# A change to a kernel

A Trainium2 kernel in raw Bass. Each change is traced through the code before it is run; then its result is given, and at the end why.

## The inputs

The reference program's inputs, by name, type and shape:

~~~text
x: float32 [4, 256, 256]
ctx_512: float32 [4, 256, 64]
g_xattn: float32 [1]
g_ffn: float32 [1]
L0_xattn_W0: float32 [8, 64, 32]
L0_xattn_a_self0: float32 [8, 32]
L0_xattn_a_neigh0: float32 [8, 32]
L0_xattn_b0: float32 [8, 32]
L0_xattn_W1: float32 [8, 256, 32]
L0_xattn_a_self1: float32 [8, 32]
L0_xattn_a_neigh1: float32 [8, 32]
L0_xattn_b1: float32 [8, 32]
L0_ffn_router_w: float32 [16, 256]
L0_ffn_router_bias: float32 [16]
L0_ffn_Wu: float32 [16, 256, 128]
L0_ffn_Wg: float32 [16, 256, 128]
L0_ffn_Wd: float32 [16, 128, 256]
L0_ffn_Su: float32 [1, 256, 256]
L0_ffn_Sg: float32 [1, 256, 256]
L0_ffn_Sd: float32 [1, 256, 256]
~~~

## The kernel

This version passes the check below. Parts that the changes do not touch are left out, as marked.

~~~python
from contextlib import ExitStack
import concourse.bass as bass
from concourse import mybir
F32 = mybir.dt.float32
F32R = mybir.dt.float32r
U32 = mybir.dt.uint32
I32 = mybir.dt.int32
ALU = mybir.AluOpType
ACT = mybir.ActivationFunctionType
AX = mybir.AxisListType
P = 128
HEADS, F_OUT = 8, 32
# ... lines 13 to 17 left out
EXPERTS, SHARED = 16, 2
STEPS = EXPERTS + SHARED
PAIRS = HEADS // 2
TOP = 2
# ... lines 22 to 28 stand in the diff
def flamingo_block(nc, x, ctx_t, gates, w0, w1, a_self, a_neigh, b0, b1, router_t, router_bias,
                   wu, wg, su, sg, wd, sd, out):
    B, N, D = x.shape
    T = N // P
    C = D // P
    HF = HEADS * F_OUT
    HO = F_OUT + 1
    F_IN = ctx_t.shape[1]
    LAYERS = 2
    NU = len(UNITS)
# ... lines 39 to 45 stand in the diff
    x_view = x.rearrange("g (t p) d -> g p t d", p=P)
    out_view = out.rearrange("g (t p) d -> g p t d", p=P)
    y_view = [y_tok[Y_SLOTS * P + k * TOKENS:Y_SLOTS * P + (k + 1) * TOKENS, :].rearrange(
        "(g t p) d -> g p t d", g=B, p=P) for k in range(TOP)]
    with ExitStack() as ctx:
# ... lines 51 to 54 left out
        def sem(name):
            return ctx.enter_context(nc.semaphore(name))
        ident = sb("ident", [P, P])
        pick = sb("pick", [P, 3, HEADS])
        earlier = sb("earlier", [P, P], F32R)
        ones = sb("ones", [P, P], F32R)
        first_row = sb("first_row", [P, EXPERTS])
        fills = sb("fills", [P, N // P * B])
# ... lines 63 to 69 left out
        sel_row = sb("sel_row", [P, HEADS, P], F32R)
        r_mask = sb("r_mask", [P, 2])
        kind = sb("kind", [P, 3])
        of_head = sb("of_head", [P, HEADS])
# ... lines 74 to 80 left out
        w_score = sb("w_score", [P, C, HEADS])
# ... lines 82 to 92 left out
        up_hi = sb("up_hi", [P, STEPS, 2, C * P], F32R)
        up_lo = sb("up_lo", [P, STEPS, 2, C * P], F32R)
        down_w = sb("down_w", [P, STEPS, D])
# ... lines 96 to 121 left out
        pv_t = sb("pv_t", [P, PAIRS, N])
# ... lines 123 to 127 left out
        n_var = sb("n_var", [P, B, T])
        n_rstd = sb("n_rstd", [P, B, T])
        x_hat = sb("x_hat", [P, 2, TOP, T, RW])
        x_hi = sb("x_hi", [P, B, C, N], F32R)
        x_lo = sb("x_lo", [P, B, C, N], F32R)
# ... lines 133 to 138 left out
        onehot = sb("onehot", [P, B, TOP, T, EXPERTS])
        both_hot = sb("both_hot", [P, T, EXPERTS], F32R)
        seen = sb("seen", [P, B + 1, EXPERTS], F32R)
# ... lines 142 to 148 left out
        pos_f = sb("pos_f", [P, B, TOP, T])
        pos = sb("pos", [P, B, TOP, T], U32)
# ... lines 151 to 159 left out
        table = sb("table", [P, 2])
        table_i = sb("table_i", [1, 2, TILES + 1], I32)
# ... lines 162 to 167 left out
        y_sb = pv_t
        y_got = [t[:].rearrange("p a c n -> p (a c n)").rearrange("p (a t d) -> p a t d", a=B, t=T)
                 for t in (prob, mask_t)]
        ps_edge = [psum(f"ps_edge{i}", [P, 2, N]) for i in range(2)]
        ps_rows = psum("ps_rows", [P, 2, N])
        ps_feat = psum("ps_feat", [P, C, HF])
# ... lines 174 to 180 stand in the diff
        x_landed = [sem(f"x{a}_landed") for a in range(B)]
        ctx_landed = [sem(f"ctx{a}_landed") for a in range(B)]
# ... lines 183 to 185 left out
        up_landed = [sem(f"up_landed{i}") for i in range(STEPS // LOT)]
        down_landed = sem("down_landed")
# ... lines 188 to 192 left out
        up_hi_ready, up_ready = sem("up_hi_ready"), sem("up_ready")
# ... lines 194 to 199 left out
        rows_exp, rows_r_ready, rows_t_ready = sem("rows_exp"), sem("rows_r_ready"), sem("rows_t_ready")
        rows_q_ready, t_ps, t_nat_ready = sem("rows_q_ready"), sem("t_ps"), sem("t_nat_ready")
# ... lines 202 to 208 stand in the diff
        x2_ready, n_var_ready, n_rstd_ready = sem("x2_ready"), sem("n_var_ready"), sem("n_rstd_ready")
        xhat_ready, xhat_turned, xhat_copied = sem("xhat_ready"), sem("xhat_turned"), sem("xhat_copied")
        hi_ready, lo_ready = sem("hi_ready"), sem("lo_ready")
        logits_ready, rexp_in, rexp_out = sem("logits_ready"), sem("rexp_in"), sem("rexp_out")
        hot_ready, ranks_ready, pos_ready = sem("hot_ready"), sem("ranks_ready"), sem("pos_ready")
        scattered = [sem(f"scattered{a}") for a in range(B)]
        table_ready = sem("table_ready")
        table_turned, table_i_ready = sem("table_turned"), sem("table_i_ready")
# ... lines 217 to 222 left out
        ht_done, hto_done, y_done, y_ready = sem("ht_done"), sem("hto_done"), sem("y_done"), sem("y_ready")
        y_row_ready = sem("y_row_ready")
        y_landed = [[sem(f"y_landed{k}{g}") for g in range(B)] for k in range(TOP)]
        rows_out = sem("rows_out")
        block = ctx.enter_context(nc.Block())
        W = B * C * N
        clears = ((EXPERTS * TOKENS + P) * RW + P * W - 1) // (P * W)
        def unit(k):
            return UNITS[k] if 0 <= k < NU else (None, None)
        def graph_after(k, layer):
# ... lines 233 to 239 stand in the diff
                sp.dma_start(x_res[:, a], x_view[a]).then_inc(x_landed[a], 16)
                sp.dma_start(xc_t[0:F_IN, a, :], ctx_t[a]).then_inc(ctx_landed[a], 16)
# ... lines 242 to 262 left out
            def load_up(n):
                first = n * LOT
                if first >= RAW_SLOTS:
                    sp.wait_ge(up_ready, first - RAW_SLOTS + LOT)
                for k, (routed, shared) in enumerate(((wu, su), (wg, sg))):
                    slot = first % RAW_SLOTS
                    r = max(0, min(LOT, EXPERTS - first))
                    sp.dma_start(up_raw[:, slot:slot + r, k, :], routed[:, first:first + r, :]
                                 ).then_inc(up_landed[n], 16)
                    if r < LOT:
                        sp.dma_start(up_raw[:, slot + r:slot + LOT, k, :], shared).then_inc(up_landed[n], 16)
            for n in range(RAW_SLOTS // LOT):
# ... lines 275 to 278 left out
            for n in range(RAW_SLOTS // LOT, STEPS // LOT):
                load_up(n)
            sp.dma_start(down_w[:, 0:EXPERTS, :], wd).then_inc(down_landed, 16)
            sp.dma_start(down_w[:, EXPERTS:STEPS, :], sd).then_inc(down_landed, 16)
            sp.wait_ge(table_i_ready, 1)
            x_of = [None]
            def load_tile(j):
                if j % 8 == 0:
                    x_of[0] = nc.values_load_multi_w_load_instructions(
                        table_i[0:1, 1, j:min(j + 8, TILES)], engines=[mybir.EngineType.SP], min_val=0,
                        max_val=EXPERTS * TOKENS, skip_runtime_bounds_check_because="tables() makes no larger row")[1]
                if j >= X_SLOTS:
                    sp.wait_ge(y_row_ready, j - X_SLOTS + 1)
                    sp.wait_ge(y_ready, j - X_SLOTS + 1)
# ... lines 293 to 298 left out
            for i in range(Y_SLOTS):
                sp.wait_ge(y_sent[i], 16 * len(range(i, TILES, Y_SLOTS)))
# ... lines 301 to 305 left out
            sp.wait_ge(out_stored, 16 * B)
        @block.gpsimd
        def _(pool):
# ... lines 309 to 313 left out
            pool.memset(ident[:], 0.0).then_inc(pool_const, 1)
# ... lines 315 to 319 left out
            pool.memset(ones[:].bitcast(F32), 1.0).then_inc(const_ready, 1)
            pool.memset(seen[:, 0].bitcast(F32), 0.0).then_inc(const_ready, 1)
# ... lines 322 to 330 left out
            def mask_scale(a):
# ... lines 332 to 341 left out
            def rows_split(k):
                pool.wait_ge(rows_exp, k + 1)
                if k >= 2:
                    pool.wait_ge(edge_ready, PAIRS * (k - 1))
                pool.tensor_tensor(rows_r[:, k % 2], rows_e[:], rows_h[:].bitcast(F32), ALU.subtract
                                   ).then_inc(rows_r_ready, 1)
            def scale_features(k):
                i = UNITS[k][1]
                pool.wait_ge(raw_ready, k + 1)
                raw = feat_raw[:].rearrange("p c (h o) -> p c h o", h=HEADS)
# ... lines 352 to 356 left out
                if k >= 2:
                    pool.wait_ge(pv_done, PAIRS * (k - 1))
                weight = feat[:, k % 2, :, :, F_OUT:HO]
                pool.tensor_tensor(feat[:, k % 2, :, :, 0:F_OUT], raw,
                                   weight.to_broadcast([P, C, HEADS, F_OUT]), ALU.mult
                                   ).then_inc(feat_ready, 1)
            def norm_rstd(a):
                pool.wait_ge(n_var_ready, a + 1)
                pool.tensor_tensor(n_rstd[:, a], n_var[:, a], minus_half[:], ALU.pow).then_inc(n_rstd_ready, 1)
            def low_part(e):
                pool.wait_ge(up_hi_ready, e + 1)
                pool.tensor_tensor(up_lo[:, e], up_raw[:, e % RAW_SLOTS], up_hi[:, e].bitcast(F32),
                                   ALU.subtract).then_inc(up_ready, 1)
            def router_constants():
                pool.affine_select(out=earlier_f, in_=earlier_f, compare_op=ALU.is_gt, fill=0.0, base=0,
                                   pattern=[[1, P]], channel_multiplier=-1).then_inc(router_const, 1)
                pool.affine_select(out=upto[:], in_=upto[:], compare_op=ALU.is_ge, fill=0.0, base=0,
                                   pattern=[[1, EXPERTS], [-1, EXPERTS]], channel_multiplier=0
                                   ).then_inc(router_const, 1)
                for tile, pattern, base, along in (
                        (first_row, [[TOKENS, EXPERTS]], 0, 0), (fills, [[P, N // P * B]], 0, 0),
                        (tile_no, [[0, 1]], 0, 1), (tile_row, [[0, 1]], 0, P), (spare, [[P, Y_SLOTS]], 0, 1),
                        (tok, [[TOKENS, TOP], [P, T]], Y_SLOTS * P, 1)):
                    pool.iota(tile[:], pattern=pattern, base=base, channel_multiplier=along,
# ... lines 381 to 383 left out
            def scatter(a):
                pool.wait_ge(pos_ready, a + 1)
                pool.wait_ge(xhat_copied, a + 1)
                if a == 0:
                    pool.wait_ge(zeroed, 16 * clears)
                for t in range(T):
                    for k in range(TOP):
                        pool.indirect_dma_start(
                            x_rows[:], bass.IndirectOffsetOnAxis(pos[:, a, k, t:t + 1], 0), x_hat[:, a % 2, k, t, :], None
                        ).then_inc(scattered[a], 16)
            def send(j):
                pool.wait_ge(y_row_ready, j + 1)
                pool.wait_ge(y_ready, j + 1)
# ... lines 397 to 416 stand in the diff
        def _(act):
# ... lines 418 to 431 left out
            def evict_features(k):
                act.wait_ge(feat_ps, k + 1)
                if k:
                    act.wait_ge(feat_ready, k)
                act.activation(feat_raw[:], ps_feat[:], ACT.Copy).then_inc(raw_ready, 1)
            def evict_t(k):
                act.wait_ge(t_ps, k + 1)
                if k >= 2:
                    act.wait_ge(p_done, HEADS * (k - 1))
# ... lines 441 to 453 stand in the diff
                if turned:
                    act.wait_ge(z_turned, turned)
                if k - turned:
                    act.wait_ge(x2_ready, k - turned)
                act.activation(att[:], z[:], ACT.Exp).then_inc(elu_exp, 1)
                act.wait_ge(elu_exp, k + 1)
                act.activation(z[:], z[:], ACT.Relu).then_inc(elu_act, 1)
            def evict_h1(a):
                act.wait_ge(z_turned, a + 1)
                if a >= 2:
                    act.wait_ge(feat_ps, SLOT[(a - 2, 1)] + 1)
                act.activation(h1_t[:, a % 2].rearrange("p c n -> p (c n)"), ps_mix, ACT.Copy, bias=-1.0
                               ).then_inc(h1_ready, 1)
            def mask_exp(a):
                act.wait_ge(m_scale_ready, a + 1)
                if a:
                    act.wait_ge(mask_turned, a)
                for t in range(T):
                    last = act.activation(mask[:, t], x_less[:, t], ACT.Exp, scale=m_scale[:, a, t:t + 1])
                last.then_inc(mask_ready, 1)
            def take_gate(a):
                act.wait_ge(m_scale_ready, a + 1)
                act.activation(x_res[:, a].rearrange("p t d -> p (t d)"), x_res[:, a].rearrange("p t d -> p (t d)"),
                               ACT.Identity, bias=less_gate[:, 0:1]).then_inc(xg_ready, 1)
            def high_part(e):
                act.wait_ge(up_landed[e // LOT], 32 if (e // LOT + 1) * LOT <= EXPERTS else 64)
                act.activation(up_hi[:, e].rearrange("p k f -> p (k f)"),
                               up_raw[:, e % RAW_SLOTS].rearrange("p k f -> p (k f)"), ACT.Copy
                               ).then_inc(up_hi_ready, 1)
            def evict_mask(a):
                act.wait_ge(mask_turned, a + 1)
                act.activation(mask_t[:, a].rearrange("p c n -> p (c n)"), ps_mix, ACT.Copy
                               ).then_inc(mask_t_ready, 1)
            def high(a):
                act.wait_ge(xhat_turned, a + 1)
                if a == 0:
                    act.wait_ge(zeroed, 16 * clears)
                act.activation(x_hi[:, a].rearrange("p c n -> p (c n)"), ps_mix, ACT.Copy
                               ).then_inc(hi_ready, 1)
            def copy_hat(a):
                act.wait_ge(xhat_ready, a + 1)
                if a >= 2:
                    act.wait_ge(scattered[a - 2], 16 * TOP * T)
                act.activation(x_hat[:, a % 2, 1, :, 0:D], x_hat[:, a % 2, 0, :, 0:D], ACT.Copy
                               ).then_inc(xhat_copied, 1)
            def route_exp(a):
                act.wait_ge(rexp_in, a + 1)
# ... lines 501 to 530 stand in the diff
                    act.wait_ge(ug_read, s - 1)
                act.activation(th[:, s % 2], ps_edge[s % 2][:, 0, :], ACT.Tanh, scale=0.5).then_inc(tanh_done, 1)
            def tile_high(j):
# ... lines 534 to 536 left out
                act.activation(xt_hi[:, j % 2], ps_xt[j % 2], ACT.Copy).then_inc(hi_done, 1)
# ... lines 538 to 542 left out
            def tile_ht(j):
# ... lines 544 to 546 left out
                act.activation(ht_r[:, j % 2], ps_ht[j % 2], ACT.Copy).then_inc(hto_done, 1)
            def tile_y(j):
# ... lines 549 to 551 left out
                act.activation(y_sb[:, j % Y_SLOTS], ps_y[j % 2], ACT.Copy,
                               scale=x_in[:, j % X_SLOTS, D + 1:D + 2]).then_inc(y_ready, 1)
# ... lines 554 to 556 left out
            act.wait_ge(gate_ready, 2)
# ... lines 558 to 567 stand in the diff
                    tile_high(j + 1)
                if j < TILES:
                    tile_tanh(j)
                if 0 <= j - 1 < TILES:
                    tile_ht(j - 1)
                if 0 <= j - 2 < TILES:
                    tile_y(j - 2)
            for s in range(EARLY, SHARED_STEPS):
                gate_tanh(s)
            for i in range(Y_SLOTS):
                act.wait_ge(y_sent[i], 16 * len(range(i, TILES, Y_SLOTS)))
            for g in range(B):
                act.dma_start(y_got[1][:, g], y_view[1][g]).then_inc(y_landed[1][g], 16)
        @block.vector
        def _(dve):
# ... lines 583 to 591 left out
            def row_masks():
                dve.wait_ge(const_ready, 7)
                cols = ident[:].rearrange("p (g q) -> p g q", g=GROUPS)
                rows = cols[:, :, 0:8].rearrange("p g (v j) -> p g v j", j=4)
                for j in range(3):
                    mark(dve.tensor_reduce(kind[:, j:j + 1], rows[:, :, :, j], AX.XY, ALU.add))
                mark(dve.tensor_tensor(of_head[:], pick[:, 0, :], pick[:, 1, :], ALU.add))
                settle()
                mark(dve.tensor_copy(sel_row[:], of_head[:].unsqueeze(2).to_broadcast([P, HEADS, P])))
# ... lines 601 to 650 left out
            def row_biases(k):
# ... lines 652 to 664 left out
            def feature_weights(k):
                dve.wait_ge(t_nat_ready, k + 1)
                if k >= 2:
                    dve.wait_ge(pv_done, PAIRS * (k - 1))
                dve.tensor_tensor(feat[:, k % 2, :, :, F_OUT], t_nat[:, k % 2, :, 1, :], t_nat[:, k % 2, :, 2, :],
                                  ALU.max).then_inc(weight_ready, 1)
            def edge(k, h):
# ... lines 672 to 677 left out
                if n >= 4:
                    dve.wait_ge(pv_done, n // 2 - 1)
# ... lines 680 to 684 left out
            def normalise(k):
                dve.wait_ge(pv_turned, k + 1)
                pv = ps_nat[:].rearrange("p t (h o) -> p t h o", h=HEADS)
                link(dve.reciprocal(inv_sum[:].unsqueeze(3), pv[:, :, :, F_OUT:HO]))
                if k:
                    dve.wait_ge(elu_sum, k)
                dve.tensor_tensor(z[:].rearrange("p t (h o) -> p t h o", h=HEADS), pv[:, :, :, 0:F_OUT],
                                  inv_sum[:].unsqueeze(3).to_broadcast([P, T, HEADS, F_OUT]), ALU.mult
                                  ).then_inc(z_done, 1)
            def add_elu(k):
                a, i = UNITS[k]
                dve.wait_ge(elu_act, k + 1)
                dve.scalar_tensor_tensor(att[:], att[:], 1.0, z[:], ALU.min, ALU.add).then_inc(elu_sum, 1)
                if i == 1:
                    dve.wait_ge(elu_sum, k + 1)
                    dve.wait_ge(xg_ready, a + 1)
                    dve.scalar_tensor_tensor(x_res[:, a], att[:], gate[:, 0:1], x_res[:, a],
                                             ALU.mult, ALU.add).then_inc(x2_ready, 1)
            def norm_stats(a):
                dve.wait_ge(x2_ready, a + 1)
                moments(x_res[:, a], n_var[:, a], n_var_ready)
            def hat(a):
# ... lines 707 to 715 left out
            def low(a):
                dve.wait_ge(hi_ready, a + 1)
                dve.tensor_tensor(x_lo[:, a].rearrange("p c n -> p (c n)"), ps_mix,
                                  x_hi[:, a].rearrange("p c n -> p (c n)").bitcast(F32),
                                  ALU.subtract).then_inc(lo_ready, 1)
            def router_weights():
                dve.wait_ge(router_landed, 32)
# ... lines 723 to 729 stand in the diff
                                       ALU.add))
                dve.tensor_tensor(r_exp[:], logits, logit_max[:].unsqueeze(2).to_broadcast([P, T, EXPERTS]),
                                  ALU.subtract).then_inc(rexp_in, 1)
            def top_two(a):
                for t in range(T):
                    mark(dve.max(top8[:, t], biased[:, t]))
                settle()
                for t in range(T):
                    mark(dve.max_index(top_at[:, t], top8[:, t], biased[:, t]))
                settle()
                link(dve.tensor_copy(top_at_f[:], top_at[:]))
            def hot(a):
# ... lines 742 to 750 left out
                link(dve.tensor_tensor(seen[:, a + 1], seen[:, a].bitcast(F32), both_hot[:, 0].bitcast(F32), ALU.add))
                dve.tensor_tensor(seen[:, a + 1], seen[:, a + 1].bitcast(F32), both_hot[:, 1].bitcast(F32), ALU.add
                                  ).then_inc(hot_ready, 1)
            def weigh(a):
                dve.wait_ge(rexp_out, a + 1)
                link(dve.tensor_tensor(weighed[:], onehot[:, a],
                                       r_exp[:].unsqueeze(1).to_broadcast([P, TOP, T, EXPERTS]), ALU.mult))
                link(dve.tensor_reduce(r_top[:], weighed[:], AX.X, ALU.add))
                link(dve.tensor_tensor(r_sum[:], r_top[:, 0], r_top[:, 1], ALU.add))
                link(dve.reciprocal(r_inv[:], r_sum[:]))
                mark(dve.scalar_tensor_tensor(x_hat[:, a % 2, :, :, D + 1], r_top[:], half_gate[:, 0:1],
# ... lines 762 to 768 stand in the diff
                                       place[:].unsqueeze(1).to_broadcast([P, TOP, T, EXPERTS]), ALU.mult))
                link(dve.tensor_reduce(pos_f[:, a], placed[:], AX.X, ALU.add))
                settle()
# ... lines 772 to 778 stand in the diff
                link(dve.tensor_tensor(cum_e, upto[:],
# ... lines 780 to 782 left out
                mark(dve.tensor_reduce(table[:, 0:1], whole[:], AX.X, ALU.add))
# ... lines 784 to 786 left out
                link(dve.scalar_tensor_tensor(table[:, 1:2], table[:, 0:1], float(TOKENS), off_row[:],
                                              ALU.mult, ALU.add))
                mark(dve.tensor_scalar(table[:, 1:2], table[:, 1:2], float(EXPERTS * TOKENS), None, ALU.min))
# ... lines 790 to 833 stand in the diff
                dve.scalar_tensor_tensor(hid[:, s % 2], th[:, s % 2], 1.0, u, ALU.add, ALU.mult).then_inc(q_done, 1)
                dve.wait_ge(q_done, s + 1)
                if s >= 2:
                    dve.wait_ge(down_done, s - 1)
                dve.scalar_tensor_tensor(hid_out[:, s % 2], hid[:, s % 2], 0.5, gt, ALU.mult, ALU.mult
                                         ).then_inc(ug_read, 1)
            def base(g):
                dve.wait_ge(down_done, SHARED * (g + 1))
                dve.scalar_tensor_tensor(x_res[:, g], ps_acc[:], gate[:, 1:2], x_res[:, g], ALU.mult, ALU.add
                                         ).then_inc(base_ready, 1)
# ... lines 844 to 875 left out
            dve.memset(ps_pv[:], 0.0).then_inc(pv_zeroed, 1)
# ... lines 877 to 880 left out
            row_biases(0)
            mask_stats(2)
            feature_weights(0)
            for k in range(NU):
# ... lines 885 to 897 stand in the diff
                    tile_low(j + 1)
                tile_hid(j)
                result_rows(j)
# ... lines 901 to 914 stand in the diff
                nat_free[bank] = (sem_of_reader, value)
            def four_turns(src, done):
                for t in range(T):
                    for c in range(C):
                        last = pe.transpose(ps_mix[:, c * N + t * P:c * N + (t + 1) * P],
                                            src[:, t, c * P:(c + 1) * P], ident[:])
                last.then_inc(done, 1)
            def turn_mask(a):
                pe.wait_ge(mask_ready, a + 1)
                take(0, mask_t_ready, a + 1)
                four_turns(mask, mask_turned)
            def rows(k):
                a, i = UNITS[k]
# ... lines 928 to 939 left out
                                         start=(c == 0), stop=(c == chunks - 1))
# ... lines 941 to 948 stand in the diff
                                         start=True, stop=True)
                    else:
                        for c in range(C):
                            last = pe.matmul(ps_feat[:, t], h1_t[:, a % 2, c, t * P:(t + 1) * P], w_raw[1][:, c, :],
                                             start=(c == 0), stop=(c == C - 1))
                last.then_inc(feat_ps, 1)
            def spread_t(k):
                pe.wait_ge(rows_q_ready, k + 1)
                take(1, t_nat_ready, k + 1)
                W = 3 * HEADS
                for c in range(C):
                    last = pe.matmul(ps_nat[:, 1, c * W:(c + 1) * W], rows_q[:, c * P:(c + 1) * P],
                                     pick[:].rearrange("p j h -> p (j h)"), start=True, stop=True)
                last.then_inc(t_ps, 1)
            def edges(k, j):
                n = PAIRS * k + j
# ... lines 965 to 972 left out
            def weighted(k, j):
                n = PAIRS * k + j
# ... lines 975 to 984 stand in the diff
                        last = pe.matmul(ps_pv[at:at + HO, j, :], feat[:, k % 2, c, h, :],
# ... lines 986 to 992 stand in the diff
                    for j in range(PAIRS):
                        last = pe.transpose(ps_nat[:, t, j * P:(j + 1) * P], pv_t[:, j, t * P:(t + 1) * P], ident[:])
                last.then_inc(pv_turned, 1)
            def turn_z(k, a):
                pe.wait_ge(elu_sum, k + 1)
                take(0, h1_ready, a + 1)
                four_turns(att, z_turned)
            def turn_hat(a):
                pe.wait_ge(xhat_ready, a + 1)
                take(0, lo_ready, a + 1)
                four_turns(x_hat[:, a % 2, 0], xhat_turned)
# ... lines 1004 to 1061 stand in the diff
                    pe.wait_ge(h_done, TILES)
                if s >= 2:
# ... lines 1064 to 1069 left out
                                         m[:, g, c, :], start=(j == 0), stop=(j == len(todo) - 1))
                last.then_inc(up_done, 1)
# ... lines 1072 to 1081 stand in the diff
                    last = pe.matmul(ps_acc[:, t, :], hid_out[:, s % 2, t * P:(t + 1) * P], down_w[:, e, :],
                                     start=(s % SHARED == 0 and t == 0), stop=(s % SHARED == SHARED - 1),
                                     skip_group_check=True)
                last.then_inc(down_done, 1)
            def turn_tile(j):
# ... lines 1087 to 1089 left out
                for c in range(C):
                    last = pe.transpose(ps_xt[j % 2][:, c, :], x_in[:, j % X_SLOTS, c * P:(c + 1) * P], ident[:])
# ... lines 1092 to 1103 left out
            def turn_h(j):
                pe.wait_ge(h_done, j + 1)
                if j >= 2:
                    pe.wait_ge(hto_done, j - 1)
                pe.transpose(ps_ht[j % 2], h_r[:, j % 2], ident[:]).then_inc(ht_done, 1)
            def tile_down(j, e):
                pe.wait_ge(hto_done, j + 1)
                if j >= 2:
                    pe.wait_ge(y_ready, j - 1)
# ... lines 1113 to 1141 stand in the diff
                table_i[0:1, 0, 0:TILES], engines=[mybir.EngineType.PE], min_val=0, max_val=EXPERTS - 1,
                skip_runtime_bounds_check_because="tables() takes the smaller of it and the last expert")
            turn_tile(0)
            for j in range(TILES + 2):
                if j + 1 < TILES:
                    turn_tile(j + 1)
                if j < TILES:
                    tile_up(j, experts[j])
                if 0 <= j - 1 < TILES:
                    turn_h(j - 1)
                if 0 <= j - 2 < TILES:
                    tile_down(j - 2, experts[j - 2])
            for s in range(EARLY, SHARED_STEPS):
                up(s)
                if s > EARLY:
                    down(s - 1)
            down(SHARED_STEPS - 1)
# ... lines 1159 to 1199 left out
~~~

## The check

Each version is built for the chip and then run in the instruction-level simulator with its race detector on. The run must end, and the outputs must be finite and agree with the reference within bounds. A version can fail by a data race, a semaphore race, a deadlock, NaN or inf, wrong values, a read of memory that it has not written, or a refusal by the build. The simulator fills memory that was never written with NaN and refuses most reads of bytes that still belong to an earlier tile. The race detector takes semaphore waits and drains, with what follows from them, as order. Queue order serves between TensorE's matmuls and transposes, except in the row-tile case below; on another engine it does not order a compute instruction's write after an earlier compute instruction's read, whatever the distance. It also counts as data races, when nothing orders them, two engines on one PSUM bank and 32-partition quadrant, reads included; two matmuls from different row tiles of one tiling mode into one bank and quadrant; and two Pool instructions in which different Q7 cores both read or both write the same 16 partitions, the cores being counted from each operand's start partition. A wait on an engine's compute instruction covers its earlier compute instructions. Most reads of SBUF or PSUM bytes last written under another tensor's name are refused, padding included.

## Change 1, to the kernel above

~~~diff
--- before.py
+++ after.py
@@ -22,7 +22,7 @@
 X_SLOTS, Y_SLOTS, R_SLOTS = 7, 4, 8
 LOT = 3
 RAW_SLOTS = 6
-UNITS = ((0, 0), (1, 0), (2, 0), (0, 1), (3, 0), (1, 1), (2, 1), (3, 1))
+UNITS = ((0, 0), (1, 0), (2, 0), (3, 0), (0, 1), (1, 1), (2, 1), (3, 1))
 MASK_SLOT = {-1: 0, 0: 1, 1: 2, 2: 3}
 SLOT = {u: k for k, u in enumerate(UNITS)}
 GROUPS = 4
@@ -39,7 +39,7 @@
     TOKENS = B * N
     TILES = TOKENS * TOP // P + EXPERTS - 1
     SHARED_STEPS = SHARED * B
-    EARLY = SHARED_STEPS // 2
+    EARLY = SHARED * (B - 1)
     RW = D + 2
     x_rows = nc.dram_tensor("x_rows", [EXPERTS * TOKENS + P, RW], F32)
     y_tok = nc.dram_tensor("y_tok", [Y_SLOTS * P + TOP * TOKENS, D], F32)
@@ -174,7 +174,8 @@
         ps_pv = psum("ps_pv", [P, PAIRS, N])
         ps_nat = psum("ps_nat", [P, T, 512])
         ps_mix = ps_nat[:, 0, :]
-        ps_acc = ps_feat
+        ps_route = ps_feat[:].rearrange("p c f -> p (c f)")
+        ps_acc = ps_pv[:, 0:T]
         ps_xt = [ps_nat[:, 0, 0:N].rearrange("p (c q) -> p c q", c=C), ps_nat[:, 1, 0:N].rearrange("p (c q) -> p c q", c=C)]
         ps_ht = [ps_rows[:, 0, 0:P], ps_feat[:, 0, 0:P]]
         ps_y = [ps_pv[:, 0, :], ps_pv[:, 2, :]]
@@ -202,7 +203,7 @@
         raw_ready, weight_ready, feat_ready = sem("raw_ready"), sem("weight_ready"), sem("feat_ready")
         pv_zeroed, edge_ready, p_done, pv_done = (sem("pv_zeroed"), sem("edge_ready"), sem("p_done"),
                                                   sem("pv_done"))
-        pv_out, pv_turned = sem("pv_out"), sem("pv_turned")
+        pv_out, pv_turned = [sem(f"pv_out{i}") for i in range(2)], sem("pv_turned")
         elu_exp = sem("elu_exp")
         z_done, elu_act, elu_sum, z_turned, h1_ready = (sem("z_done"), sem("elu_act"), sem("elu_sum"),
                                                         sem("z_turned"), sem("h1_ready"))
@@ -233,7 +234,8 @@
             a, i = unit(k)
             return a if i == layer else None
         def weights_of(k):
-            return range(3 * k, min(3 * k + 3, STEPS)) if k >= 0 else ()
+            n = {0: 0, 1: 1, 4: 2, 5: 3, 6: 4, 7: 5}.get(k)
+            return range(LOT * n, LOT * n + LOT) if n is not None else ()
         @block.sync
         def _(sp):
             def load_graph(a):
@@ -397,20 +399,29 @@
                 pool.indirect_dma_start(
                     y_tok[:], bass.IndirectOffsetOnAxis(y_row[:, j % R_SLOTS:j % R_SLOTS + 1], 0),
                     y_sb[:, j % Y_SLOTS, :], None).then_inc(y_sent[j % Y_SLOTS], 16)
-            for k in range(-1, NU + 2):
-                if k in MASK_SLOT:
-                    mask_scale(MASK_SLOT[k])
-                if k == -1:
-                    router_constants()
+            mask_scale(0)
+            router_constants()
+            rows_split(0)
+            scale_features(0)
+            mask_scale(1)
+            for k in range(NU):
+                if graph_after(k - 2, 1) is not None:
+                    norm_rstd(graph_after(k - 2, 1))
                 if k + 1 < NU:
                     rows_split(k + 1)
-                    scale_features(k + 1)
-                if graph_after(k - 1, 1) is not None:
-                    norm_rstd(graph_after(k - 1, 1))
-                if graph_after(k - 2, 1) is not None:
-                    scatter(graph_after(k - 2, 1))
+                if k + 2 < B:
+                    mask_scale(k + 2)
+                if graph_after(k - 3, 1) is not None:
+                    scatter(graph_after(k - 3, 1))
                 for e in weights_of(k):
                     low_part(e)
+                if k + 1 < NU:
+                    scale_features(k + 1)
+            norm_rstd(2)
+            scatter(1)
+            norm_rstd(3)
+            scatter(2)
+            scatter(3)
             for j in range(TILES):
                 send(j)
         @block.scalar
@@ -441,13 +452,12 @@
                     act.wait_ge(weight_ready, k - 1)
                 act.activation(t_nat[:, k % 2].rearrange("p c j h -> p (c j h)"),
                                ps_nat[:, 1, 0:C * 3 * HEADS], ACT.Copy).then_inc(t_nat_ready, 1)
-            def evict_pv(k):
-                act.wait_ge(pv_done, PAIRS * (k + 1))
+            def evict_pv(k, half):
+                act.wait_ge(pv_done, PAIRS * k + 2 * half + 2)
                 if k:
                     act.wait_ge(pv_turned, k)
-                for half in range(2):
-                    last = act.activation(pv_t[:, 2 * half:2 * half + 2], ps_pv[:, 2 * half:2 * half + 2], ACT.Copy)
-                last.then_inc(pv_out, 1)
+                act.activation(pv_t[:, 2 * half:2 * half + 2], ps_pv[:, 2 * half:2 * half + 2], ACT.Copy
+                               ).then_inc(pv_out[half], 1)
             def elu(k):
                 act.wait_ge(z_done, k + 1)
                 turned = sum(1 for b, l in UNITS[:k] if l == 0)
@@ -501,30 +511,33 @@
                 act.activation(r_exp[:], r_exp[:], ACT.Exp).then_inc(rexp_out, 1)
             def task(k, h):
                 before, after = k - 1, k + 1
-                gone, routed = graph_after(before, 1), graph_after(before - 1, 1)
-                if h == 0 and 0 <= before < NU:
-                    evict_pv(before)
-                if h == 2 and 0 <= after < NU:
+                gone, routed = graph_after(k - 2, 1), graph_after(k - 3, 1)
+                if h == 0 and graph_after(k - 2, 0) is not None:
+                    evict_h1(graph_after(k - 2, 0))
+                if h == 1 and 0 <= before < NU:
+                    evict_pv(before, 1)
+                if h == 1 and 0 <= after < NU:
                     row_exps(after)
-                    evict_features(after)
+                if h == 2 and k in MASK_SLOT:
+                    mask_exp(MASK_SLOT[k])
+                    take_gate(MASK_SLOT[k])
                 if h == 2 and routed is not None:
                     route_exp(routed)
-                if h == 3 and 0 <= before < NU:
+                if h == 5 and 0 <= before < NU:
                     elu(before)
-                if h == 4 and 0 <= after < NU:
+                if h == 5 and 0 <= after < NU:
                     evict_t(after)
-                if h == 5 and graph_after(before, 0) is not None:
-                    evict_h1(graph_after(before, 0))
                 if h == 5 and k in MASK_SLOT:
-                    mask_exp(MASK_SLOT[k])
-                    take_gate(MASK_SLOT[k])
-                if h == 6 and k in MASK_SLOT:
                     evict_mask(MASK_SLOT[k])
-                if h == 7 and gone is not None:
+                if h == 5 and gone is not None:
                     high(gone)
                     copy_hat(gone)
-                if h in (1, 4, 7) and h // 3 < len(weights_of(k)):
-                    high_part(weights_of(k)[h // 3])
+                if h == 6 and 0 <= after < NU:
+                    evict_features(after)
+                if h == 7 and 0 <= k < NU:
+                    evict_pv(k, 0)
+                if h in (3, 4, 7) and weights_of(k):
+                    high_part(weights_of(k)[(3, 4, 7).index(h)])
             def gate_tanh(s):
                 act.wait_ge(up_done, s + 1)
                 if s >= 2:
@@ -558,10 +571,20 @@
             for k in range(-1, NU):
                 for h in range(HEADS):
                     task(k, h)
-            for h in range(2 * HEADS):
-                task(NU + h // HEADS, h % HEADS)
-                if h % 4 == 2:
-                    gate_tanh(h // 4)
+            evict_pv(NU - 1, 1)
+            route_exp(1)
+            elu(NU - 1)
+            high(2)
+            copy_hat(2)
+            gate_tanh(0)
+            route_exp(2)
+            gate_tanh(1)
+            high(3)
+            copy_hat(3)
+            gate_tanh(2)
+            route_exp(3)
+            for s in range(3, EARLY):
+                gate_tanh(s)
             tile_high(0)
             for j in range(TILES + 2):
                 if j + 1 < TILES:
@@ -723,7 +746,7 @@
                 link(dve.tensor_copy(rt_hi[:], rt_raw[:]))
                 dve.tensor_tensor(rt_lo[:], rt_raw[:], rt_hi[:].bitcast(F32), ALU.subtract).then_inc(rt_ready, 1)
             def top_two_in(a):
-                logits = ps_mix[:, 0:T * EXPERTS].rearrange("p (t e) -> p t e", t=T)
+                logits = ps_route[:, 0:T * EXPERTS].rearrange("p (t e) -> p t e", t=T)
                 dve.wait_ge(logits_ready, a + 1)
                 mark(dve.tensor_reduce(logit_max[:], logits, AX.X, ALU.max))
                 link(dve.tensor_tensor(biased[:], logits, rbias[:].unsqueeze(1).to_broadcast([P, T, EXPERTS]),
@@ -762,7 +785,7 @@
                                               r_inv[:].unsqueeze(1).to_broadcast([P, TOP, T]), ALU.mult, ALU.mult))
             def positions(a):
                 dve.wait_ge(ranks_ready, a + 1)
-                ranks = ps_mix[:, 0:T * EXPERTS].rearrange("p (t e) -> p t e", t=T)
+                ranks = ps_route[:, 0:T * EXPERTS].rearrange("p (t e) -> p t e", t=T)
                 link(dve.tensor_tensor(place[:], ranks, first_row[:].unsqueeze(1).to_broadcast([P, T, EXPERTS]),
                                        ALU.add))
                 link(dve.tensor_tensor(placed[:], onehot[:, a],
@@ -772,7 +795,7 @@
                 dve.tensor_copy(pos[:, a], pos_f[:, a]).then_inc(pos_ready, 1)
             def tables():
                 F = N // P * B
-                counts = ps_mix[:, T * EXPERTS:(T + 1) * EXPERTS]
+                counts = ps_route[:, T * EXPERTS:(T + 1) * EXPERTS]
                 link(dve.tensor_tensor(begun, counts.unsqueeze(2).to_broadcast([P, EXPERTS, F]),
                                        fills[:].unsqueeze(1).to_broadcast([P, EXPERTS, F]), ALU.is_gt))
                 link(dve.tensor_reduce(n_tiles[:], begun, AX.X, ALU.add))
@@ -790,44 +813,41 @@
                 dve.tensor_scalar(table[:, 0:1], table[:, 0:1], float(EXPERTS - 1), None, ALU.min
                                   ).then_inc(table_ready, 1)
                 dve.wait_ge(table_turned, 1)
-                dve.tensor_copy(table_i[:], ps_mix[0:1, 0:2 * P].rearrange("p (k q) -> p k q", k=2)[:, :, 0:TILES + 1]
+                dve.tensor_copy(table_i[:], ps_route[0:1, 0:2 * P].rearrange("p (k q) -> p k q", k=2)[:, :, 0:TILES + 1]
                                 ).then_inc(table_i_ready, 1)
             def task(k, h):
                 before, after = k - 1, k + 1
-                gone, routed = graph_after(before, 1), graph_after(before - 1, 1)
+                done, gone, routed = (graph_after(k - n, 1) for n in (1, 2, 3))
+                if h == 0 and 0 <= after < NU:
+                    row_biases(after)
                 if h == 0 and routed is not None:
-                    low(routed)
-                if h == 1 and 0 <= after < NU:
-                    row_biases(after)
+                    top_two_in(routed)
+                if h == 1 and gone is not None:
+                    hat(gone)
                 if h == 1 and routed is not None:
-                    top_two_in(routed)
-                if h == 2 and 0 <= before < NU:
-                    normalise(before)
-                if k == 0 and h in (2, 4):
+                    top_two(routed)
+                    hot(routed)
+                if h == 2 and routed is not None:
+                    weigh(routed)
+                if h == 3 and routed is not None:
+                    positions(routed)
+                if k == 0 and h in (3, 5):
                     gat_weights(1, (h // 2 - 1,))
-                if k == 0 and h == 6:
+                if k == 0 and h == 7:
                     mask_stats(3)
                 if k == 1 and h == 3:
                     half_gates()
                     router_weights()
-                if h == 3 and routed is not None:
-                    top_two(routed)
                 if h == 4 and 0 <= before < NU:
+                    normalise(before)
+                if h == 6 and gone is not None:
+                    low(gone)
+                if h == 6 and 0 <= before < NU:
                     add_elu(before)
-                if h == 3 and routed is not None:
-                    hot(routed)
-                if h == 4 and routed is not None:
-                    weigh(routed)
-                if h == 5 and 0 <= after < NU:
+                if h == 6 and 0 <= after < NU:
                     feature_weights(after)
-                if h == 5 and gone is not None:
-                    norm_stats(gone)
-                if h == 5 and routed is not None:
-                    positions(routed)
-                if h == 5 and routed == B - 1:
-                    tables()
-                if h == 6 and gone is not None:
-                    hat(gone)
+                if h == 7 and done is not None:
+                    norm_stats(done)
             def shared_step(s):
                 u, gt = ps_edge[s % 2][:, 0, :], ps_edge[s % 2][:, 1, :]
                 dve.wait_ge(tanh_done, s + 1)
@@ -885,13 +905,38 @@
                 for h in range(HEADS):
                     edge(k, h)
                     task(k, h)
-            for h in range(2 * HEADS):
-                task(NU + h // HEADS, h % HEADS)
-                if h % 4 == 3:
-                    shared_step(h // 4)
-                if h == 10:
-                    base(0)
+            top_two_in(1)
+            hat(2)
+            top_two(1)
+            hot(1)
+            weigh(1)
+            normalise(NU - 1)
+            positions(1)
+            add_elu(NU - 1)
+            norm_stats(3)
+            low(2)
+            shared_step(0)
+            top_two_in(2)
+            top_two(2)
+            hot(2)
+            weigh(2)
+            hat(3)
+            shared_step(1)
+            positions(2)
+            low(3)
+            shared_step(2)
+            base(0)
+            top_two_in(3)
+            top_two(3)
+            hot(3)
+            weigh(3)
+            shared_step(3)
+            positions(3)
+            tables()
             base(1)
+            for s in range(4, EARLY):
+                shared_step(s)
+            base(2)
             tile_low(0)
             for j in range(TILES):
                 if j + 1 < TILES:
@@ -901,14 +946,14 @@
             settle()
             for s in range(EARLY, SHARED_STEPS):
                 shared_step(s)
-                if s % SHARED == SHARED - 1:
-                    base(s // SHARED)
             for g in range(B):
+                if SHARED * g >= EARLY:
+                    base(g)
                 for k in range(TOP):
                     bring(g, k)
         @block.tensor
         def _(pe):
-            nat_free = [None, None]
+            nat_free = [None, None, None]
             def take(bank, sem_of_reader, value):
                 if nat_free[bank] is not None:
                     pe.wait_ge(*nat_free[bank])
@@ -941,8 +986,7 @@
                 last.then_inc(rows_ready, 1)
             def features(k):
                 a, i = UNITS[k]
-                if k:
-                    pe.wait_ge(raw_ready, k)
+                take(2, raw_ready, k + 1)
                 for t in range(T):
                     if i == 0:
                         last = pe.matmul(ps_feat[:, t], xc_t[:, a, t * P:(t + 1) * P], w_raw[0][:, 0, :],
@@ -975,10 +1019,10 @@
                 pe.wait_ge(p_done, 2 * (n + 1))
                 if j == 0:
                     pe.wait_ge(feat_ready, k + 1)
-                    if k:
-                        pe.wait_ge(pv_out, k)
-                    else:
+                    if k == 0:
                         pe.wait_ge(pv_zeroed, 1)
+                if j % 2 == 0 and k:
+                    pe.wait_ge(pv_out[j // 2], k)
                 for c in range(C):
                     for h in range(2 * j, 2 * j + 2):
                         at = 64 * (h % 2)
@@ -986,7 +1030,8 @@
                                          prob[:, (HEADS * k + h) % 4, c, :], start=(c == 0), stop=(c == C - 1))
                 last.then_inc(pv_done, 1)
             def turn_pv(k):
-                pe.wait_ge(pv_out, k + 1)
+                for half in range(2):
+                    pe.wait_ge(pv_out[half], k + 1)
                 take(0, z_done, k + 1)
                 take(1, z_done, k + 1)
                 for t in range(T):
@@ -1004,58 +1049,55 @@
             def route(a):
                 if a == 0:
                     pe.wait_ge(rt_ready, 1)
-                take(0, rexp_in, a + 1)
+                take(2, rexp_in, a + 1)
                 for t in range(T):
                     parts = [(x_hi, rt_hi), (x_lo, rt_hi), (x_hi, rt_lo)]
                     todo = [(c, l, r) for c in range(C) for l, r in parts]
                     for j, (c, l, r) in enumerate(todo):
-                        last = pe.matmul(ps_mix[:, t * EXPERTS:(t + 1) * EXPERTS], l[:, a, c, t * P:(t + 1) * P],
+                        last = pe.matmul(ps_route[:, t * EXPERTS:(t + 1) * EXPERTS], l[:, a, c, t * P:(t + 1) * P],
                                          r[:, c, :], start=(j == 0), stop=(j == len(todo) - 1))
                 last.then_inc(logits_ready, 1)
             def ranks(a):
                 pe.wait_ge(hot_ready, a + 1)
                 if a < B - 1:
-                    take(0, pos_ready, a + 1)
+                    take(2, pos_ready, a + 1)
                 else:
-                    take(0, table_ready, 1)
+                    take(2, table_ready, 1)
                 for t in range(T):
                     todo = [(earlier, both_hot[:, t]), (ones, seen[:, a])] + [(ones, both_hot[:, s]) for s in range(t)]
                     for j, (w, m) in enumerate(todo):
-                        last = pe.matmul(ps_mix[:, t * EXPERTS:(t + 1) * EXPERTS], w[:], m,
+                        last = pe.matmul(ps_route[:, t * EXPERTS:(t + 1) * EXPERTS], w[:], m,
                                          start=(j == 0), stop=(j == len(todo) - 1))
                 if a == B - 1:
-                    last = pe.matmul(ps_mix[:, T * EXPERTS:(T + 1) * EXPERTS], ones[:], seen[:, B], start=True,
+                    last = pe.matmul(ps_route[:, T * EXPERTS:(T + 1) * EXPERTS], ones[:], seen[:, B], start=True,
                                      stop=True)
                 last.then_inc(ranks_ready, 1)
             def turn_table():
                 pe.wait_ge(table_ready, 1)
-                take(0, table_i_ready, 1)
+                take(2, table_i_ready, 1)
                 for k in range(2):
-                    last = pe.matmul(ps_mix[0:1, k * P:(k + 1) * P], table[:, k:k + 1], ident[:], start=True, stop=True)
+                    last = pe.matmul(ps_route[0:1, k * P:(k + 1) * P], table[:, k:k + 1], ident[:], start=True, stop=True)
                 last.then_inc(table_turned, 1)
-            def task(k, h):
-                before, after = k - 1, k + 1
-                gone, routed = graph_after(before, 1), graph_after(before - 1, 1)
-                if h == 0 and 0 <= after < NU:
-                    rows(after)
-                if h == 2 and 0 <= after < NU:
+            def task(k, j):
+                before, after, later = k - 1, k + 1, k + 2
+                gone, routed = graph_after(k - 2, 1), graph_after(k - 3, 1)
+                if j == 0 and 0 <= before < NU:
+                    turn_pv(before)
+                if j == 0 and routed is not None:
+                    ranks(routed)
+                if j == 1 and after < NU:
                     features(after)
-                if h == 0 and routed is not None:
-                    route(routed)
-                if h == 1 and 0 <= before < NU:
-                    turn_pv(before)
-                if h == 4 and 0 <= after < NU:
                     spread_t(after)
-                if h == 5 and graph_after(before, 0) is not None:
+                if j == 1 and k in MASK_SLOT:
+                    turn_mask(MASK_SLOT[k])
+                if j == 1 and gone is not None:
+                    turn_hat(gone)
+                if j == 2 and later < NU:
+                    rows(later)
+                if j == 2 and gone is not None:
+                    route(gone)
+                if j == 3 and graph_after(before, 0) is not None:
                     turn_z(before, graph_after(before, 0))
-                if h == 4 and routed is not None:
-                    ranks(routed)
-                if h == 5 and routed == B - 1:
-                    turn_table()
-                if h == 6 and k in MASK_SLOT:
-                    turn_mask(MASK_SLOT[k])
-                if h == 7 and gone is not None:
-                    turn_hat(gone)
             def up(s):
                 g, e = s // SHARED, EXPERTS + s % SHARED
                 if EARLY <= s < EARLY + 2:
@@ -1072,10 +1114,8 @@
             def down(s):
                 g, e = s // SHARED, EXPERTS + s % SHARED
                 pe.wait_ge(ug_read, s + 1)
-                if s == 0:
-                    pe.wait_ge(raw_ready, NU)
                 if s == EARLY:
-                    pe.wait_ge(hto_done, TILES)
+                    pe.wait_ge(y_ready, TILES)
                 if s and s % SHARED == 0:
                     pe.wait_ge(base_ready, g)
                 for t in range(T):
@@ -1113,29 +1153,44 @@
                 pe.matmul(ps_y[j % 2], ht_r[:, j % 2], down_w[:, bass.ds(e, 1), :], start=True, stop=True
                           ).then_inc(y_done, 1)
             pe.wait_ge(const_ready, 7)
-            for h in range(HEADS):
-                task(-1, h)
+            rows(0)
+            features(0)
+            spread_t(0)
+            turn_mask(0)
             edges(0, 0)
             edges(0, 1)
+            rows(1)
             for k in range(NU):
                 for j in range(PAIRS):
-                    task(k, 2 * j)
                     if j + 2 < PAIRS:
                         edges(k, j + 2)
-                    elif k + 1 < NU:
+                    weighted(k, j)
+                    if j + 2 >= PAIRS and k + 1 < NU:
                         edges(k + 1, j + 2 - PAIRS)
-                    weighted(k, j)
-                    task(k, 2 * j + 1)
-            for h in range(2 * HEADS):
-                task(NU + h // HEADS, h % HEADS)
-                if h == 0:
-                    pe.wait_ge(up_ready, STEPS)
-                    pe.wait_ge(down_landed, 32)
-                if h % 4 == 2:
-                    up(h // 4)
-                if h % 4 == 0 and h:
-                    down(h // 4 - 1)
-            down(EARLY - 1)
+                    task(k, j)
+            turn_pv(NU - 1)
+            ranks(1)
+            turn_hat(2)
+            pe.wait_ge(up_ready, STEPS)
+            pe.wait_ge(down_landed, 32)
+            up(0)
+            route(2)
+            up(1)
+            down(0)
+            ranks(2)
+            down(1)
+            up(2)
+            turn_hat(3)
+            up(3)
+            route(3)
+            down(2)
+            ranks(3)
+            turn_table()
+            down(3)
+            for s in range(4, EARLY):
+                up(s)
+            for s in range(4, EARLY):
+                down(s)
             pe.wait_ge(base_ready, EARLY // SHARED)
             pe.wait_ge(table_i_ready, 1)
             _, experts = nc.values_load_multi_w_load_instructions(
~~~

### Trace

1. Hunks in diff order.
- UNITS: graph 3 layer 0 moves to slot 3, (0,1) to slot 4.
- EARLY: SHARED_STEPS // 2 becomes SHARED * (B - 1); B is 4, so 4 becomes 6.
- PSUM views: `ps_route` is new on `ps_feat`; `ps_acc` moves from `ps_feat` to `ps_pv[:, 0:T]`.
- `pv_out` becomes two semaphores, one per half.
- `weights_of`: lots at k = 0, 1, 4, 5, 6, 7.
- Pool: new order of masks, splits, rstd and scatters.
- ACT: `evict_pv` per half, new task slots, explicit tail.
- DVE: logits, ranks, counts and table are read from `ps_route`; new slots and tail; `base` moves.
- PE: `nat_free` has three entries; `features`, `route`, `ranks` and `turn_table` take entry 2; `weighted` waits per half; `down` drops `raw_ready` and now waits `y_ready` at s == EARLY; new loop and tail.

2. Weight lots. With LOT 3, n = 0..5 covers e = 0..17, all 18 steps. Pool calls `low_part` in the same order as ACT's `high_part`, since both use `weights_of(k)`. The ACT index (3, 4, 7) yields three items for each such k. The counts hold.

3. h1 slots. `evict_h1(2)` runs at ACT k=4 (graph_after(2,0)=2) and waits `feat_ps` at SLOT[(0,1)]+1 = 5. `features(4)` is issued at PE k=3, j=1, so it arrives. `evict_h1(3)` at k=5 waits 6, and `features(5)` is issued at k=4. No cycle there.

4. Does the split `pv_out` still guard the PV banks? `weighted(k,0)` waits `pv_out[0]` at k, and `weighted(k,2)` waits `pv_out[1]` at k. ACT evicts half 0 at (k, h=7) and half 1 at (k+1, h=1). `turn_pv(k)` waits both at k+1. Pairs 0,1 (half 0) and pairs 2,3 (half 1) are each read only after `pv_done` 4k+2 and 4k+4. If N is 256, half 0 is one 2 KiB bank and half 1 the next, so PE in one half does not touch ACT's bank.

5. Does `down(0)` overwrite unread PV data in `ps_pv[:, 0:T]`? `turn_pv(NU-1)` precedes it on PE and waits `pv_out[0]` at 8 and `pv_out[1]` at 8. That covers the reads, which replaces the dropped `raw_ready` wait. Before tile results use `ps_y[0]`, `pe.wait_ge(base_ready, EARLY // SHARED)` waits 3, and base(0..2) run before the tiles. After the tiles, `down(6)` waits `y_ready` at TILES. The accumulator is guarded.

6. A middle trip for deadlock. At (k, j=1) PE's `spread_t(k+1)` takes bank 1, whose last reader is `(z_done, k)`. DVE signals it in `normalise(k-1)` at h=4, after `edge(k,4)`, which needs `edges(k,2)`; that was issued at j=0. `weighted(k,0)` is issued too. PE resumes, and `weighted(k,1)` was issued before task(k,1), so `edge(k,6)` can follow. No cycle in the printed lines.

7. Tail order. PE `up(0)`, `route(2)`, `up(1)`, `down(0)` needs `ug_read` 1 from `shared_step(0)`. DVE then needs `logits_ready` 3, already issued before `down(0)`. `ranks(2)` needs hot(2), which precedes `hat(3)` and `shared_step(1)`. `down(1)` needs shared_step(1), which does not depend on later PE work. `turn_hat(3)` follows `up(2)`; ACT `high(3)` and DVE `low(3)` follow. `down(2)` waits `base_ready` 1 and `ug_read` 3, from `shared_step(2)` and `base(0)`; `base(0)` waits `down_done` 2. The tail flows.

8. Moving `route` off bank 0: which wait covered its operands? `route(a)` reads `x_hi[:, a]` and `x_lo[:, a]`. The printed body holds `if a == 0: pe.wait_ge(rt_ready, 1)` and one `take`, no explicit `hi_ready` or `lo_ready`. Before the change, `turn_hat(a)` ran at h=7 with `take(0, lo_ready, a + 1)`, and `route(a)` came at the next k, h=0 with `take(0, rexp_in, a + 1)`. `take` does `pe.wait_ge(*nat_free[bank])`, so that call waited `lo_ready >= a+1`. The bank handover was also the data wait. It covered `x_hi` too, since `low(a)` itself waits `hi_ready`.

9. After the change `route(a)` calls `take(2, rexp_in, a + 1)`. For a=0 at k=6: entry 2 was last set by `features(7)` with `(raw_ready, 8)` at (6, j=1). So PE waits `raw_ready` 8, an ACT `evict_features(7)` at task(6, h=6). That ACT instruction follows `high(0)` at h=5, so `x_hi` is covered there. `x_lo[:, 0]` is written by DVE `low(0)` at task(6, h=6). Does the ACT eviction at h=6 imply that DVE work? `evict_features(7)` waits `feat_ps` and `feat_ready` 7, which names Pool's `scale_features(6)`, earlier work. `edges` and `rows` bodies are partly left out, so this trip is not closed with certainty; a later one serves better.

10. `route(3)` in the tail, where nearly everything is printed. PE order: `ranks(2)`, `down(1)`, `up(2)`, `turn_hat(3)`, `up(3)`, `route(3)`. `turn_hat(3)` waits entry 0, the previous `(lo_ready, 3)`, and stores `(lo_ready, 4)`. No later bank 0 take appears before `route(3)`. Entry 2 holds `(pos_ready, 3)` from `ranks(2)`. On DVE the order is `shared_step(1)`, `positions(2)`, `low(3)`, `shared_step(2)`. A wait on `pos_ready` 3 covers `positions(2)` and earlier, stopping just before `low(3)`.

11. Could `up(3)` supply it? Its operands are graph 1, and its buffer is `ps_edge[1]`, last read by `shared_step(1)`, before `low(3)` on DVE. Some of its lines are left out, but a reuse wait there reaches only that step. `x_hi[:, 3]` is likewise written by ACT `high(3)`, after `gate_tanh(1)` and before `gate_tanh(2)`; `up(3)` needs nothing later than that first one. So nothing orders either write of graph 3 with `route(3)`. `high(3)` cannot even start until `turn_hat(3)` completes on the same queue, so PE reaches the reads close behind it.

12. The same gap at `route(2)`: entry 2 is `(pos_ready, 2)` from `ranks(1)`; DVE `positions(1)` precedes `add_elu(NU - 1)`, `norm_stats(3)` and `low(2)`. The intervening `up_ready` and `down_landed` waits say nothing of `low(2)`. TensorE's queue order gives nothing about a DVE or ACT write.

13. Weighing. The missing `lo_ready` order is certain on any schedule as an unordered SBUF write and read pair. Its consequence may also be a read of memory that it has not written, if PE reads `x_lo` before its first write, but that depends on timing. The first fault expected is the data race on `x_lo` (and `x_hi`) between `low`/`high` and `route`. A deadlock or a PSUM clash was not found in the printed lines. The forecast is a data race.

Verdict before the run: it fails with a data race (chance of passing: 5 in 100).

### Result

The version failed with a data race.

~~~text
RaceCondition: Single-core race (core 0)
READ(x_lo) without proper synchronization with prior op WRITE(x_lo) which is DVE instruction #251, but this READ is only synchronized with DVE instructions through #248.
Prior Instruction I-1985 : DVE TensorTensor wait:S[hi_ready]>=1 out=[dt.float32r@x_lo_set:[[2048, 128], [1, 512]]] in=[dt.float32@ps_nat_set:[[1024, 128], [1, 512]], dt.float32@x_hi_set:[[2048, 128], [1, 512]]] op=AluOpType.subtract  update:S[lo_ready]++1
Current Instruction I-3138 :  PE Matmult out=[dt.float32@ps_feat_set:[[512, 128], [1, 16]]] in=[dt.float32r@rt_hi_set:[[32, 128], [1, 16]], dt.float32r@x_lo_set:[[2048, 128], [1, 128]]] start_tensor_calc=False stop_tensor_calc=False tile_size=(128, 128) tile_position=(0, 0) 
~~~

## Trying a fix

Step 8 found it, and the place is `route(0)` of step 9: I-1985, waiting `hi_ready` 1, is `low(0)`, DVE #251; I-3138 is covered only through #248. An explicit `lo_ready` wait in `route` mends every graph, and the later `up` reads too.

~~~diff
--- before.py
+++ after.py
@@ -1050,4 +1050,5 @@
                 if a == 0:
                     pe.wait_ge(rt_ready, 1)
+                pe.wait_ge(lo_ready, a + 1)
                 take(2, rexp_in, a + 1)
                 for t in range(T):
~~~

`low(a)` signals `lo_ready` after waiting `hi_ready`, so both halves are ordered before `route(a)`. The new wait could deadlock, but in the loop `low` follows `edge(k, 6)`, whose `edges(k, 3)` is already queued; in the tail `low(2)` and `low(3)` need only PE work issued before their routes. No semaphore or space is added. A second race behind this one, perhaps in left-out lines, is the main risk. Chance of passing: 77 in 100.

The patched version passed the check.

The pass confirms that the missing `lo_ready` wait was the fault in `route`, and it showed no deadlock from the new wait; the patched version was not run on a chip. The patch cures the fault. It gives up the unsafe overlap of `route(a)` with `low(a)` and keeps the rest of the change. That the wait mends "the later `up` reads too" is a guess at left-out lines of `up`, which may hold waits of their own.

## Why change 1 failed

The deciding rule, from the check, is that between two engines only semaphore waits, drains and what follows from them give order. The Trainium skill's architecture overview agrees that engines run in parallel and that unsynchronized access to one memory is a real hazard. Before the change, the wait stored by `turn_hat(a)` and taken up by `route(a)` protected these reads. A chip could route on stale or partly written `x_lo`; not run.

The trace in hindsight. The forecast was right, by the real cause. Step 8 decided it: "The bank handover was also the data wait."

Step 9 reached the very pair that the message names, with the right wait `raw_ready` 8, but left it open because of left-out bodies. The message settles that doubt: the race detector found no wait that covers the write. Steps 10 to 12 found the same missing wait at `route(3)` and `route(2)`; the run stopped before naming those. Step 11 rested partly on left-out lines of `up`. The possible read of unwritten memory in step 13 was not seen; the run stopped at the race. The patched version's wait covers all four graphs, and its pass agrees with steps 4 to 7, which found no PSUM clash and no deadlock.

To carry over. When a PSUM result moves to another bank with its own handover record, check what the old bank's wait also ordered: here the reader of the previous contents was the instruction that wrote the next matmul's SBUF operand.
